# A change to a kernel

A Trainium2 kernel in raw Bass. Each change is traced through the code before it is run; then its result is given, and at the end why.

## The inputs

From the reference program:

~~~python
kernel_name = 'mk_decoder_postln_d1_seqx_r4_99ec3c'
~~~

The reference program's inputs, by name, type and shape:

~~~text
x: float32 [4, 1024, 256]
ctx_768: float32 [4, 64, 192]
mask_BxS2_bf1: bool [4, 64]
L0_attn_norm1_w: float32 [256]
L0_attn_norm2_w: float32 [256]
L0_attn_in_proj_w: float32 [1024, 256]
L0_attn_in_proj_b: float32 [1024]
L0_attn_conv_w: float32 [512, 1, 4]
L0_attn_conv_b: float32 [512]
L0_attn_x_proj_w: float32 [96, 512]
L0_attn_dt_proj_w: float32 [512, 64]
L0_attn_dt_proj_b: float32 [512]
L0_attn_A_log: float32 [512, 16]
L0_attn_D_ssm: float32 [512]
L0_attn_out_proj_w: float32 [256, 512]
L0_attn_out_proj_b: float32 [256]
L0_attn_proj_write_w: float32 [256, 256]
L0_attn_proj_read_w: float32 [256, 256]
L0_attn_decay: float32 []
L0_xattn_Wq: float32 [256, 256]
L0_xattn_Wk: float32 [192, 256]
L0_xattn_Wv: float32 [192, 256]
L0_xattn_Wo: float32 [256, 256]
L0_ffn_Wg: float32 [256, 8]
L0_ffn_bg: float32 [8]
L0_ffn_W1: float32 [8, 256, 1024]
L0_ffn_b1: float32 [8, 1024]
L0_ffn_W2: float32 [8, 1024, 256]
L0_ffn_b2: float32 [8, 256]
L0_ffn_gamma: float32 [256]
L0_ffn_beta: float32 [256]
~~~

## The kernel

This version passes the check below. Parts that the changes do not touch are left out, as marked.

~~~python
from contextlib import ExitStack
import numpy as np
import concourse.bass as bass
from concourse import mybir
ALU = mybir.AluOpType
ACT = mybir.ActivationFunctionType
AX = mybir.AxisListType
F32 = mybir.dt.float32
BF16 = mybir.dt.bfloat16
I32 = mybir.dt.int32
U32 = mybir.dt.uint32
U8 = mybir.dt.uint8
# ... lines 13 to 27 left out
def decoder_layer(nc, x, ctxT, ctx_mask, norm1_w, norm2_w, in_wT, in_b, conv_w, conv_b, xp_wT, dt_wT, dt_b,
# ... lines 29 to 43 left out
    HALF = T // 2
    JT = HALF // P
# ... lines 46 to 73 left out
    with ExitStack() as ctx:
# ... lines 75 to 150 left out
        xd = carve(HALF)
# ... lines 152 to 244 left out
        consts_step = sem("consts_step")
        consts_ready = sem("consts_ready")
        dve_setup = sem("dve_setup")
        act_setup = sem("act_setup")
        squares = sem("squares")
        root = sem("root")
        inverse = sem("inverse")
        inv_std = sem("inv_std")
        normed = sem("normed")
        tap0_ready = sem("tap0_ready")
        conv_step = sem("conv_step")
        xm_ready = sem("xm_ready")
        soft_abs = sem("soft_abs")
        soft_exp = sem("soft_exp")
        soft_log = sem("soft_log")
        small_found = sem("small_found")
        slope_ready = sem("slope_ready")
        cubic_step = sem("cubic_step")
        series_step = sem("series_step")
        gate_ready = sem("gate_ready")
        replaced = sem("replaced")
        dt_ready = sem("dt_ready")
        dtu_ready = sem("dtu_ready")
        b_by_act = sem("b_by_act")
        b_by_pool = sem("b_by_pool")
        da_ready = sem("da_ready")
        dbu_full = sem("dbu_full")
        scanned = sem("scanned")
        c_stored = sem("c_stored")
        c_loaded = [sem(f"c_loaded{q}") for q in range(4)]
        carried = sem("carried")
        c_weighed = sem("c_weighed")
        summed = sem("summed")
        y_kept = sem("y_kept")
        diag_ready = sem("diag_ready")
        xb_ready = sem("xb_ready")
        sum01 = sem("sum01")
        base_ready = sem("base_ready")
        ln_stats = sem("ln_stats")
        ln_done = sem("ln_done")
        blocks_ready = sem("blocks_ready")
        score_max = sem("score_max")
        expo = sem("expo")
        sum_inv = sem("sum_inv")
        route_step = sem("route_step")
        gap_exp = sem("gap_exp")
        routed = sem("routed")
        steps_ready = sem("steps_ready")
        xs_zeroed = sem("xs_zeroed")
        xs_sorted = sem("xs_sorted")
        xs_loaded = sem("xs_loaded")
        w_ready = [sem("w_ready0"), sem("w_ready1")]
        tileT_full = sem("tileT_full")
        tileT_ready = sem("tileT_ready")
        hid_full = sem("hid_full")
        hid_ready = sem("hid_ready")
        gelu_ready = sem("gelu_ready")
        turn_full = sem("turn_full")
        hidT_ready = sem("hidT_ready")
        y_full = sem("y_full")
        y_ready = sem("y_ready")
        y_stored = sem("y_stored")
        picked_in = [sem(f"picked_in{q}") for q in range(B)]
        x2_stored = sem("x2_stored")
        x2_first = sem("x2_first")
        x2_middle = sem("x2_middle")
        eps_ready = sem("eps_ready")
        expert_ready = sem("expert_ready")
        fin_step = sem("fin_step")
        fin_root = sem("fin_root")
        stored = sem("stored")
        waits_passed = sem("waits_passed")
        CONSTS = 10
        CHUNKS = NS * KI
        ITEMS = 8
        GROUPS = B // 2
        RUN = ITEMS * CHUNKS
        TAIL = 60
        DA_SLOTS, H_SLOTS, C_SLOTS = 6, 8, 4
        FILL_BANKS = 2
# ... lines 325 to 346 stand in the diff
        for g0 in range(GROUPS):
            for slot_at in range(-1, ITEMS + 1):
                for r in range(CHUNKS):
                    for name, times, shift, by, later in STAGES:
                        if r in times and 0 <= slot_at + shift < ITEMS:
                            now = (g0 * (ITEMS + 2) + slot_at) * CHUNKS + r
                            assert not drained_by[by] or drained_by[by][-1] <= now + later
                            assert len(bg_jobs) < 2 or bg_jobs[-2][2] <= now + 1
                            drained_by[by].append(now + later)
                            bg_at[name, g0 * ITEMS + slot_at + shift, times.index(r)] = (len(bg_jobs), len(drained_by[by]))
                            bg_jobs.append((by, len(drained_by[by]), now + later))
        def filled(name, i, j):
            return bg_at[name, i, j][0] + 1
        def taken(name, i, j):
            return bg_at[name, i, j][1]
        def bg_bank(name, i, j):
            return FILL_BANKS + bg_at[name, i, j][0] % 2
        def alone(engine):
            engine.sem_inc(waits_passed, 1)
        def chunk(c):
            q, n, f = c // CHUNKS, c % CHUNKS // KI, c % KI
            return q, n, f
        def item_at(p):
            q = p // 2
            return p % 2, q, q // 2, q % 2
        def when(c):
            s, r = divmod(c, CHUNKS)
            items = [q if 0 <= q < ITEMS else None for q in (s - 1, s, s + 1, s + 2)]
            return (r, *items)
        order_d = [("score", 0, 0), ("score", 0, 1), ("score", 1, 0), ("score", 1, 1)]
        order_a = []
        for t in range(TT + 2):
            order_d += [("score", t + 2, n) for n in range(2) if t + 2 < TT]
            order_d += [("out", t - 1, 0)] if 1 <= t <= TT else []
            order_a += [("probs", t, n) for n in range(2) if t < TT]
            order_a += [("heads", t - 2, 0)] if t >= 2 else []
        assert len(order_d) == len(order_a) == 3 * TT
        def score_job(t, n):
            return order_d.index(("score", t, n))
        def out_job(t):
            return order_d.index(("out", t, 0))
        def probs_job(t, n):
            return order_a.index(("probs", t, n))
        def heads_job(t):
            return order_a.index(("heads", t, 0))
        GAP_STEP = NT + 1
        SEL_STEP = GAP_STEP + NT + 4
        FIN_NORM = 3 * TT + 1
        FIN_PER = TT + TT + 2 * FIN_NORM + 3
        batch_order = [0, B - 1] + list(range(1, B - 1))
        turn_order = [(k, 2 * q + half) for q in batch_order for half in range(2) for k in range(KD)]
        assert CH == 2 * B and x2_out.offset == x2[:, NT - TT:NT, :].offset
        block = ctx.enter_context(nc.Block())
        loads = [
            (in_w_sb[:, :, :], in_wT.rearrange("(k p) f -> p k f", p=P)),
            (out_w_sb[:, :, :], out_wT.rearrange("(k p) f -> p k f", p=P)),
            (xp_w_sb[:, :, :], xp_wT.rearrange("(k p) f -> p k f", p=P)),
            (dt_w_sb[:, :], dt_wT),
            (write_w_sb[:, :, :], write_wT.rearrange("(k p) f -> p k f", p=P)),
            (read_w_sb[:, :, :], read_wT.rearrange("(k p) f -> p k f", p=P)),
            (wq_sb[:, :, :], Wq.rearrange("(k p) f -> p k f", p=P)),
            (wo_sb[:, :, :], Wo.rearrange("(k p) f -> p k f", p=P)),
            (norm_sb[:, 0, :], norm1_w),
            (norm_sb[:, 1, :], norm2_w),
            (in_b_sb[:, :], in_b),
            (conv_w_sb[:, :, :], conv_w),
            (conv_b_sb[:, :], conv_b),
            (dt_b_sb[:, :], dt_b),
            (d_sb[:, :], D_ssm),
            (alog_sb[:, :, :], A_log),
            (out_b_sb[:, :], out_b.rearrange("(a n) -> a n", a=1).broadcast_to([P, D])),
            (lng[:, 0:1], decay.rearrange("(a n) -> a n", a=1).broadcast_to([P, 1])),
            (mask_u8[:, :, :], ctx_mask.rearrange("(a b) m -> a b m", a=1)),
            (wk_sb[:, :, :], Wk.rearrange("(c p) f -> p c f", p=CP)),
            (wv_sb[:, :, :], Wv.rearrange("(c p) f -> p c f", p=CP)),
            (wg_sb[:, :, :], Wg.rearrange("(k p) f -> p k f", p=P)),
            (bg_sb[:, :], bg.rearrange("(a n) -> a n", a=1).broadcast_to([P, E])),
            (gamma_sb[:, :], gamma.rearrange("(a n) -> a n", a=1).broadcast_to([P, D])),
            (beta_sb[:, :], beta.rearrange("(a n) -> a n", a=1).broadcast_to([P, D])),
        ] + [(ctx_sb[:, :, b, r * M:(r + 1) * M], ctxT[b].rearrange("(c p) m -> p c m", p=CP))
             for b in range(B) for r in range(2)]
        LOADED = 16 * len(loads)
        ZEROED = 16 * (-(-(TILES + 1) // 4) + (TILES - FEWEST) // 4)
        def load_expert(engine, e, r):
            one = bass.ds(e, 1)
            engine.dma_start(w1_sb[:, r, :, :], W1[one].rearrange("a (k p) f -> p (a k) f", p=P)).then_inc(w_ready[r], 16)
            engine.dma_start(w2_sb[:, r, :, :], W2[one].rearrange("a (k p) f -> p (a k) f", p=P)).then_inc(w_ready[r], 16)
            engine.dma_start(b1_sb[:, r, :], b1[one, :].broadcast_to([P, HID])).then_inc(w_ready[r], 16)
            engine.dma_start(b2_sb[:, r, :], b2[one, :].broadcast_to([P, D])).then_inc(w_ready[r], 16)
        def expert_tiles(engine, e):
            return (engine.value_load(bound[0:1, bass.ds(e, 1)], min_val=0, max_val=TILES - 1),
                    engine.value_load(bound[0:1, bass.ds(e + 1, 1)], min_val=2, max_val=TILES))
        @block.sync
        def _(sp):
            sp.sem_inc(x2_stored, 16)
            for u in range(2):
                sp.dma_start(xin[:, u, :, :], x[u].rearrange("(t p) d -> p t d", p=P)).then_inc(x_loaded[u], 16)
            for dst, src in loads[0::2]:
                sp.dma_start(dst, src).then_inc(w_loaded, 16)
            def keep_x2(b):
                sp.wait_ge(ln_done, b * (2 * TT) + 2 * TT)
                sp.dma_start(x2_dram[bass.ds(b * TT, TT)].rearrange("t p d -> p t d"), x2_out).then_inc(x2_stored, 16)
            sp.wait_ge(consts_ready, 1)
            rows = xs_dram.rearrange("(p r) d -> p (r d)", p=P)
            for c in range(-(-(TILES + 1) // 4)):
                lo, hi = c * 4 * D, min((c + 1) * 4 * D, (TILES + 1) * D)
                sp.dma_start(rows[:, lo:hi], zeros[:, 0:hi - lo]).then_inc(xs_zeroed, 16)
            rows = ys_dram[FEWEST * P:TILES * P, :].rearrange("(p r) d -> p (r d)", p=P)
            for c in range((TILES - FEWEST) // 4):
                sp.dma_start(rows[:, c * 4 * D:(c + 1) * 4 * D], zeros[:, :]).then_inc(xs_zeroed, 16)
            def store_c(i):
                sp.wait_ge(bg_by_act, taken("xd", i, 0))
                sp.dma_start(c_dram[i * NS:(i + 1) * NS, :], xd[R + NS:R + 2 * NS, :]).then_inc(c_stored, 16)
            def keep_o2(i, j):
                u, q, m, h = item_at(i % ITEMS)
                sp.wait_ge(bg_by_dve, taken("mo", i, j))
                sp.dma_start(o2_dram[u, h * JT + j], o2_tile[:, j % 2, :]).then_inc(o2_stored[j % 2], 16)
            for g0 in range(GROUPS):
                i0 = g0 * ITEMS
                store_c(i0)
                for v in range(ITEMS * NS):
                    q, n = divmod(v, NS)
                    i = i0 + q
                    if n == 11 and q + 1 < ITEMS:
                        store_c(i + 1)
                    if n >= 12 and q - 1 >= 4:
                        keep_o2(i - 1, n - 12)
                    if n == 0:
                        sp.wait_ge(c_stored, 16 * (i + 1))
                    if v >= C_SLOTS:
                        sp.wait_ge(c_weighed, g0 * RUN + (v - C_SLOTS + 1) * KI)
                    sp.dma_start(c_rows[:, v % C_SLOTS, :], c_dram[i * NS + n:i * NS + n + 1, :].broadcast_to([P, HALF]))\
                      .then_inc(c_loaded[v % C_SLOTS], 16)
                for j in range(JT):
                    keep_o2(i0 + ITEMS - 1, j)
                for u in range(2):
                    b = g0 * 2 + u
                    if u == 0:
                        for r in range(2):
                            sp.wait_ge(o2_stored[r], 16 * (g0 + 1) * ITEMS)
                    else:
                        sp.wait_ge(act_drained, job_a(b - 1, "oT", 2 * KD) + RING)
                        sp.wait_ge(base_ready, b * 2)
                    sp.dma_start(o2, o2_dram[u].rearrange("t p d -> p t d")).then_inc(o2_again, 16)
                    if u == 1:
                        sp.wait_ge(ln_done, b * 2 * TT)
                    sp.dma_start(base, x[b].rearrange("(t p) d -> p t d", p=P)).then_inc(x_again, 16)
                    if u == 1:
                        keep_x2(b - 1)
                    sp.wait_ge(sum01, b + 1)
                    if b + 2 < B:
                        sp.dma_start(xin[:, u, :, :], x[b + 2].rearrange("(t p) d -> p t d", p=P)).then_inc(x_loaded[u], 16)
                if g0 + 1 < GROUPS:
                    keep_x2(g0 * 2 + 1)
            sp.wait_ge(x2_stored, 16 * B)
            sp.wait_ge(ln_done, B * 2 * TT)
            sp.dma_start(x2[:, 0:TT, :], x2_dram[0:TT].rearrange("t p d -> p t d")).then_inc(x2_first, 16)
            sp.dma_start(x2[:, TT:NT - TT, :], x2_dram[TT:NT - TT].rearrange("t p d -> p t d")).then_inc(x2_middle, 16)
            sp.wait_ge(xs_sorted, 16 * 2 * NT)
            sp.wait_ge(routed, 1)
            sp.dma_start(tile_in, xs_dram[0:P, :]).then_inc(xs_loaded, 16)
            tiles = sp.value_load(bound[0:1, E:E + 1], min_val=FEWEST, max_val=TILES)
            with sp.Fori(0, tiles) as i:
                sp.wait_ge(tileT_full, i + 2)
                sp.wait_ge(xs_loaded, i * 16 + 16)
                alone(sp)
                sp.dma_start(tile_in, xs_dram[bass.ds(i * P + P, P), :]).then_inc(xs_loaded, 16)
            out_v = out.rearrange("b (t p) d -> p (b t) d", p=P)
            for q in range(B):
                sp.wait_ge(fin_step, FIN_PER * (q + 1))
                sp.dma_start(out_v[:, q * TT:(q + 1) * TT, :], acc[:, q * TT:(q + 1) * TT, :]).then_inc(stored, 16)
            sp.wait_ge(stored, 16 * B)
        @block.gpsimd
        def _(pool):
            pool.memset(zeros[:, :], 0.0).then_inc(consts_ready, 1)
            pool.memset(ident[:, :], 0.0).then_inc(consts_step, 1)
            pool.memset(ones[:, :], 1.0).then_inc(consts_ready, 1)
            pool.memset(headmask[:, :], 1.0 / float(HD) ** 0.5).then_inc(consts_step, 1)
            pool.memset(pairmask[:, :], 1.0).then_inc(consts_step, 1)
            pool.memset(below[:, :], 1.0).then_inc(consts_step, 1)
            pool.iota(iota_i, pattern=[[1, T]], base=-1, channel_multiplier=-1).then_inc(consts_ready, 1)
            pool.iota(expert_i[:, :], pattern=[[1, E]], base=0, channel_multiplier=0).then_inc(consts_ready, 1)
            pool.wait_ge(consts_step, 4)
            pool.affine_select(out=below[:, :], in_=below[:, :], compare_op=ALU.is_ge, fill=0.0, base=-1,
                               pattern=[[1, P]], channel_multiplier=-1).then_inc(consts_ready, 1)
            pool.affine_select(out=ident[:, :], in_=ident[:, :], compare_op=ALU.not_equal, fill=1.0, base=0,
                               pattern=[[-1, P]], channel_multiplier=1).then_inc(consts_ready, 1)
            pool.affine_select(out=headmask[:, :], in_=headmask[:, :], compare_op=ALU.is_ge, fill=0.0, base=0,
                               pattern=[[-HD, 8]], channel_multiplier=1).then_inc(consts_step, 1)
            pool.wait_ge(consts_step, 5)
            pool.affine_select(out=headmask[:, :], in_=headmask[:, :], compare_op=ALU.is_ge, fill=0.0, base=HD - 1,
                               pattern=[[HD, 8]], channel_multiplier=-1).then_inc(consts_ready, 1)
            pool.affine_select(out=pairmask[:, 0:1], in_=pairmask[:, 0:1], compare_op=ALU.is_ge, fill=0.0,
                               base=M - 1, pattern=[[0, 1]], channel_multiplier=-1).then_inc(consts_ready, 1)
            pool.affine_select(out=pairmask[:, 1:2], in_=pairmask[:, 1:2], compare_op=ALU.is_ge, fill=0.0,
                               base=-M, pattern=[[0, 1]], channel_multiplier=1).then_inc(consts_ready, 1)
            pool.wait_ge(act_setup, 5)
            pool.affine_select(out=strip[:, :], in_=strip[:, :], compare_op=ALU.is_ge, fill=0.0, base=-1,
                               pattern=[[1, T]], channel_multiplier=-1).then_inc(consts_ready, 1)
            for g0 in range(GROUPS):
                i0 = g0 * ITEMS
                def add_bias(i):
                    u, q, m, h = item_at(i - i0)
                    rows = xin[:, u, h * JT:(h + 1) * JT, :]
                    pool.tensor_tensor(rows, rows, out_b_sb[:, :].unsqueeze(1).broadcast_to([P, JT, D]), ALU.add)\
                        .then_inc(xb_ready, 1)
                def normalise(i):
                    u, q, m, h = item_at(i - i0)
                    if i == i0:
                        pool.wait_ge(x2_stored, g0 * 32 + 16)
# ... lines 557 to 570 left out
                def spread_b(v):
                    q, n = divmod(v, NS)
                    i = i0 + q
                    if n == 0:
                        pool.wait_ge(bg_by_act, taken("uT", i, KI - 1))
                        pool.wait_ge(bg_by_act, taken("bcT", i, 0))
# ... lines 577 to 580 left out
                def weigh_c(c):
                    q, n, f = chunk(c)
                    v = c // KI
                    if f == 0:
                        pool.wait_ge(c_loaded[v % C_SLOTS], 16 * (g0 * ITEMS * NS // C_SLOTS + v // C_SLOTS + 1))
# ... lines 586 to 596 left out
                for c in range(-2 * CHUNKS, RUN + TAIL):
                    r, k, s, p, p2 = when(c)
                    if (c + 6) % KI == 0 and 0 <= (c + 6) // KI < ITEMS * NS:
# ... lines 600 to 602 left out
                    if s is not None and s < 4 and r == XB:
                        add_bias(i0 + s)
                    if p is not None and r == NORM:
                        normalise(i0 + p)
                    if p is not None and r in CUBIC:
                        soften(i0 + p, CUBIC.index(r))
                for u in range(2):
                    b = g0 * 2 + u
                    pool.wait_ge(x_again, b * 16 + 16)
                    if u == 0:
                        pool.wait_ge(bg_by_dve, taken("mo", i0 + ITEMS - 1, JT - 1))
# ... lines 614 to 654 left out
        def _(act):
# ... lines 656 to 671 left out
            def turned(b, stage, dst, scale=None, shift=0, halves_first=True):
                for j in range(2 * KD):
                    k, half = (j % KD, j // KD) if halves_first else (j // 2, j % 2)
                    kw = {} if scale is None else {"scale": scale[:, k:k + 1]}
# ... lines 676 to 680 left out
            for g0 in range(GROUPS):
                i0 = g0 * ITEMS
# ... lines 683 to 762 left out
                for c in range(-2 * CHUNKS, RUN + TAIL):
# ... lines 764 to 766 left out
                    for j in range(JS):
                        if (c + 6 - j) % KI == 0 and 0 <= (c + 6 - j) // KI < ITEMS * NS:
                            spread_b((c + 6 - j) // KI, j)
                    if k is not None and r == KEEP_Y:
                        keep_y(i0 + k)
                    if p2 is not None and r in SQUARE:
                        square(i0 + p2, SQUARE.index(r))
                    if p is not None and r - 1 in XNT:
                        j = XNT.index(r - 1)
# ... lines 776 to 778 left out
                    if p is not None and r - 1 in IN:
                        last_tap(i0 + p, IN.index(r - 1))
                    if s is not None and r - 1 in GATE:
                        f = GATE.index(r - 1)
                        if f == 0 and s >= 1:
                            act.wait_ge(bg_by_dve, taken("turn", i0 + s - 1, JT - 1))
                        bg_drain("gate", i0 + s, f, gate[:, f, :], ACT.Identity, bias=in_b_sb[:, KI + f:KI + f + 1])
                    if p is not None and r == SILU:
                        silu_conv(i0 + p)
                    if k is not None and r == SILU:
                        silu_gate(i0 + k)
                    if p is not None and r - 1 in XD:
                        i = i0 + p
                        act.wait_ge(c_stored, 16 * i)
                        bg_drain("xd", i, 0, xd[0:R + 2 * NS, :], rows=R + 2 * NS)
                    if p is not None and r - 1 in BCT:
                        i = i0 + p
                        act.wait_ge(bg_full, filled("bcT", i, 0))
                        act.activation(bc[:, p % 2, :, :], psD[:, bg_bank("bcT", i, 0), 0:JT * 2 * NS]
                                       .rearrange("p (t c) -> p t c", t=JT), ACT.Copy).then_inc(bg_by_act, 1)
                    if p is not None and r - 1 in Z:
                        decline(i0 + p, Z.index(r - 1))
                    if p is not None:
                        for f in range(KI):
                            if r == SLOPE[f]:
                                slope(i0 + p, f)
                    if r == LOGS:
                        if p is not None:
                            logarithms(i0 + p)
                        if p2 is not None:
                            log_rms(i0 + p2)
                    if p2 is not None and r == RMS:
                        find_rms(i0 + p2)
                    if p is not None and r - 1 in UT:
                        i, f = i0 + p, UT.index(r - 1)
# ... lines 814 to 876 left out
        def _(pe):
# ... lines 878 to 881 left out
            def turn(b, stage, src, ready=None, first=0):
                for j in range(2 * KD):
                    k, half = j % KD, j // KD
                    if ready is not None and k == 0:
# ... lines 886 to 913 left out
            for g0 in range(GROUPS):
                i0 = g0 * ITEMS
# ... lines 916 to 920 left out
                def turn_y(i, j):
                    pe.wait_ge(y_kept, i * JT + j + 1)
                    claim_bg("turn", i, j)
                    for f in range(KI):
                        mm = pe.transpose(psD[:, bg_bank("turn", i, j), f * P:(f + 1) * P], yT[:, j, f * P:(f + 1) * P], ident[:, :])
                    mm.then_inc(bg_full, 1)
                def leave(i, j):
                    claim_bg("mo", i, j)
                    pe.wait_ge(bg_by_dve, taken("turn", i, j))
                    product(psD[:, bg_bank("mo", i, j), 0:D], [(y[:, j % 2, f, :], out_w_sb[:, f, :]) for f in range(KI)])\
                        .then_inc(bg_full, 1)
                def turn_xn(i, k):
                    pe.wait_ge(normed, (i + 1) * JT)
                    claim_bg("xnT", i, k)
                    for t in range(JT):
                        mm = pe.transpose(psD[:, bg_bank("xnT", i, k), t * P:(t + 1) * P], xn[:, t, k * P:(k + 1) * P], ident[:, :])
                    mm.then_inc(bg_full, 1)
                def project_in(name, i, f, column):
                    pe.wait_ge(bg_by_act, taken("xnT", i, KD - 1))
                    claim_bg(name, i, f)
                    product(psD[:, bg_bank(name, i, f), :],
                            [(in_w_sb[:, k, column * P:(column + 1) * P], xnT[:, i % 2, k, :]) for k in range(KD)])\
                        .then_inc(bg_full, 1)
                def project_x(i):
                    claim_bg("xd", i, 0)
                    for k in range(KI):
                        pe.wait_ge(xm_ready, i * KI + k + 1)
                        mm = pe.matmul(psD[0:R + 2 * NS, bg_bank("xd", i, 0), :], xp_w_sb[:, k, :], xm[:, k, :],
                                       start=k == 0, stop=k == KI - 1)
                    mm.then_inc(bg_full, 1)
                def turn_bc(i):
                    claim_bg("bcT", i, 0)
                    pe.wait_ge(bg_by_act, taken("xd", i, 0))
                    for t in range(JT):
                        mm = pe.transpose(psD[:, bg_bank("bcT", i, 0), t * 2 * NS:(t + 1) * 2 * NS],
                                          xd[R:R + 2 * NS, t * P:(t + 1) * P], ident[R:R + 2 * NS, R:R + 2 * NS])
                    mm.then_inc(bg_full, 1)
                def project_dt(i, f):
                    claim_bg("z", i, f)
                    pe.matmul(psD[:, bg_bank("z", i, f), :], dt_w_sb[:, f * P:(f + 1) * P], xd[0:R, :],
                              start=True, stop=True).then_inc(bg_full, 1)
                def turn_u(i, f):
                    pe.wait_ge(dtu_ready, i * KI + f + 1)
                    claim_bg("uT", i, f)
                    for t in range(JT):
                        mm = pe.transpose(psD[:, bg_bank("uT", i, f), t * P:(t + 1) * P], dtu[:, f, t * P:(t + 1) * P], ident[:, :])
                    mm.then_inc(bg_full, 1)
                def fill(c):
                    if c % KI == 0:
                        pe.wait_ge(b_by_act, JS * (g0 * ITEMS * NS + c // KI + 1))
                        pe.wait_ge(b_by_pool, g0 * ITEMS * NS + c // KI + 1)
                    if c >= FILL_BANKS:
                        pe.wait_ge(scanned, g0 * RUN + c - FILL_BANKS + 1)
                    for j in range(JT):
                        mm = pe.transpose(psD[:, c % FILL_BANKS, j * P:(j + 1) * P],
                                          g[:, (c // KI) % 2, j, c % KI * P:(c % KI + 1) * P], ident[:, :])
                    mm.then_inc(dbu_full, 1)
                def open_y(i):
                    for j in range(JT):
                        if i > i0:
                            pe.wait_ge(y_kept, (i - 1) * JT + j + 1)
                        for f in range(KI):
                            mm = pe.matmul(psA[:, j, f * P:(f + 1) * P], xm[:, f, j * P:(j + 1) * P], diag_d[:, f, :],
                                           start=f == 0, stop=False, skip_group_check=True)
                        mm.then_inc(opened, 1)
                def add_y(c):
                    q, n, f = chunk(c)
                    if c % CHUNKS == 0:
                        open_y(i0 + q)
                    pe.wait_ge(c_weighed, g0 * RUN + c + 1)
                    for j in range(JT):
                        mm = pe.matmul(psA[:, j, f * P:(f + 1) * P], h_ring[:, c % H_SLOTS, j * P:(j + 1) * P], ident[:, :],
                                       is_transpose=True, start=False, stop=n == NS - 1, skip_group_check=True)
                    mm.then_inc(summed, 1)
                claim_a(job_a(2 * g0, "oT", 0) + RING - 1)
                claim_d(job_d(2 * g0, "mem", 0) + RING - 1)
                if g0 == 0:
                    pe.wait_ge(diag_ready, KI)
                for c in range(-2 * CHUNKS, RUN + TAIL):
                    r, k, s, p, p2 = when(c)
                    if 0 <= c + FILL_AHEAD < RUN:
                        fill(c + FILL_AHEAD)
                    if 0 <= c - SUM_AFTER < RUN:
                        add_y(c - SUM_AFTER)
                    if k is not None and r in MO:
                        leave(i0 + k, MO.index(r))
                    if p is not None and r in XNT:
                        turn_xn(i0 + p, XNT.index(r))
                    if p is not None and r in IN:
                        project_in("in", i0 + p, IN.index(r), IN.index(r))
                    if p is not None and r in XD:
# ... lines 1012 to 1021 stand in the diff
                        project_in("gate", i0 + s, GATE.index(r), KI + GATE.index(r))
                pe.wait_ge(bg_by_dve, taken("mo", i0 + ITEMS - 1, JT - 1))
                for u in range(2):
                    b = g0 * 2 + u
                    pe.wait_ge(o2_again, b * 16 + 16)
                    turn(b, "oT", o2)
                    pe.wait_ge(act_drained, job_a(b, "oT", 2 * KD) + RING)
                    pe.wait_ge(blocks_ready, b * 3 + 1)
                    for j in range(TT // 2):
                        claim_a(job_a(b, "v", j))
                        token_rows(bank_a("v", j), psA, 2 * j, oT[:, :, 1:T + 1], write_w_sb, KD).then_inc(act_full, 1)
                    for j, (i, half) in enumerate(MEM_S):
                        lo, hi = max(P * i, half * HALF), (half + 1) * HALF
                        claim_d(job_d(b, "mem", j))
                        product(psD[:, bank_d("mem", j), 0:hi - lo],
                                [(oT[:, k, P * i:P * i + P], oT[:, k, 1 + lo:1 + hi]) for k in range(KD)]).then_inc(dve_full, 1)
                    pe.wait_ge(act_drained, job_a(b, "v", TT // 2) + RING)
                    pe.wait_ge(dve_drained, job_d(b, "mem", len(MEM_S)) + RING)
                    for j in range(2 * KD):
                        k, half = j // 2, j % 2
                        claim_a(job_a(b, "rT", j))
                        tiles = [i for i in range(TT) if (i, half) in MEM_S]
                        for i in tiles:
                            lo, hi = max(P * i, half * HALF), (half + 1) * HALF
                            at0 = sm_first[(i, half)]
                            mm = pe.matmul(psA[:, bank_a("rT", j), lo - half * HALF:HALF], v_sb[:, i, k * P:(k + 1) * P],
                                           sm_flat[:, at0:at0 + hi - lo], start=i == 0, stop=i == tiles[-1])
                        mm.then_inc(act_full, 1)
                    pe.wait_ge(act_drained, job_a(b, "rT", 2 * KD) + RING)
                    for j in range(TT // 2):
                        claim_d(job_d(b, "rp", j))
                        token_rows(bank_d("rp", j), psD, 2 * j, rT, read_w_sb, KD).then_inc(dve_full, 1)
                    turn(b, "xaT", xa, ln_done, b * (2 * TT))
                    for j in range(2 * KD):
                        f, half = j // 2, j % 2
                        if f == 0:
                            pe.wait_ge(act_drained, job_a(b, "xaT", (half + 1) * KD) + RING)
                        claim_a(job_a(b, "qT", j))
                        product(psA[:, bank_a("qT", j), :], [(wq_sb[:, k, f * P:(f + 1) * P],
                                xaT[:, k, half * HALF:(half + 1) * HALF]) for k in range(KD)]).then_inc(act_full, 1)
                    pe.wait_ge(act_drained, job_a(b, "qT", 2 * KD) + RING)
                    pe.wait_ge(blocks_ready, b * 3 + 3)
                    def scores(t):
                        for n in range(2):
                            j = score_job(t, n)
                            claim_d(job_d(b, "score", j))
                            bank = psD[:, bank_d("score", j), :]
                            pe.matmul(bank, qT[:, n, t * P:(t + 1) * P], kblk[:, n, :, :].rearrange("p h m -> p (h m)"),
                                      start=True, stop=False)
                            pe.matmul(bank.rearrange("p (h m) -> p h m", h=8), mask_ones[:, :], mask_row[0:1, bass.ds(b, 1), :].broadcast_to([1, 8, M]),
                                      start=False, stop=True).then_inc(dve_full, 1)
                    def turn_probs(t):
                        for n in range(2):
                            j = probs_job(t, n)
                            pe.wait_ge(expo, b * (2 * TT) + (2 * t + n + 1))
                            claim_a(job_a(b, "probs", j))
                            for q in range(4):
                                mm = pe.transpose(psA[:, bank_a("probs", j), q * P:(q + 1) * P],
                                                  prob[:, t % 4, n, q * P:(q + 1) * P], ident[:, :])
                            mm.then_inc(act_full, 1)
                    def weigh(t):
                        j = out_job(t)
                        claim_d(job_d(b, "score", j))
                        pe.wait_ge(act_drained, job_a(b, "probs", probs_job(t, 1)) + 1 + RING)
                        for q in range(HEADS // 2):
                            mm = pe.matmul(psD[:, bank_d("score", j), q * 2 * VW:(q + 1) * 2 * VW],
                                           probT[:, t % 4, q // 4, (q % 4) * P:(q % 4 + 1) * P],
                                           vblk[:, q, :, :].rearrange("p h d -> p (h d)"), start=True, stop=True)
                        mm.then_inc(dve_full, 1)
                    def turn_heads(t):
                        j = heads_job(t)
                        pe.wait_ge(dve_drained, job_d(b, "score", out_job(t)) + 1 + RING)
                        claim_a(job_a(b, "probs", j))
                        for k in range(KD):
                            mm = pe.transpose(psA[:, bank_a("probs", j), k * P:(k + 1) * P],
                                              att[:, t % 2, k * P:(k + 1) * P], ident[:, :])
                        mm.then_inc(act_full, 1)
                    scores(0)
                    scores(1)
                    for t in range(TT + 2):
# ... lines 1102 to 1121 left out
            def logits(q):
                j = batch_order.index(q)
# ... lines 1124 to 1197 left out
        def _(dve):
# ... lines 1199 to 1269 left out
            for g0 in range(GROUPS):
                i0 = g0 * ITEMS
# ... lines 1272 to 1274 left out
                def gate_y(i, j):
                    if j == 0:
                        dve.wait_ge(gate_ready, KI * (i + 1))
                    bank = bg_wait("turn", i, j)
                    dve.tensor_tensor(y[:, j % 2, :, :], bank.rearrange("p (k t) -> p k t", k=KI),
                                      gate[:, :, j * P:(j + 1) * P], ALU.mult).then_inc(bg_by_dve, 1)
                def leave(i, j):
# ... lines 1282 to 1288 left out
                    else:
                        earlier = g0 * ITEMS + (i - i0 - 4) * 2 + j // 2
# ... lines 1291 to 1351 left out
                for c in range(-2 * CHUNKS, RUN + TAIL):
# ... lines 1353 to 1355 left out
                    if p is not None and r == 0 and item_at(p)[3] == 1:
# ... lines 1357 to 1359 left out
                    if k is not None and r - 1 in MO:
                        leave(i0 + k, MO.index(r - 1))
                    if p is not None:
                        for f in range(KI):
                            for tap in range(TAPS - 1):
                                if r == IN[f] + 4 - tap:
                                    convolve(i0 + p, f, tap)
                        if r - 2 in Z:
                            add_dt_b(i0 + p, Z.index(r - 2))
                    if k is not None and r - 1 in TURN:
                        gate_y(i0 + k, TURN.index(r - 1))
                    if p is not None:
                        for f in range(KI):
                            if r == SMALL[f]:
                                find_small(i0 + p, f)
                            if r == SERIES[f]:
                                expand(i0 + p, f)
                            if r == REPLACE[f]:
                                replace(i0 + p, f)
                            if r == FINISH[f]:
                                finish_dt(i0 + p, f)
                            if r == TIMES[f]:
# ... lines 1382 to 1608 left out
~~~

## The check

Each version is built for the chip and then run in the instruction-level simulator with its race detector on. The run must end, and the outputs must be finite and agree with the reference within bounds. A version can fail by a data race, a semaphore race, a deadlock, NaN or inf, wrong values, a read of memory that it has not written, or a refusal by the build. The simulator fills memory that was never written with NaN and refuses most reads of bytes that still belong to an earlier tile.

## Change 1, to the kernel above

~~~diff
--- before.py
+++ after.py
@@ -325,22 +325,21 @@
         FILL_AHEAD, SUM_AFTER, DECAY_AHEAD, WEIGH_AFTER = 2, 6, 4, 4
         XB, NORM, KEEP_Y = 1, 1, 6
         XNT = [3, 4]
-        SQUARE = [4, 5, 8, 9]
-        IN = [7, 9, 11, 13]
-        SILU = 19
-        XD, BCT = [22], [24]
-        Z = [25, 27, 29, 31]
-        SLOPE, LOGS, RMS = [33, 33, 40, 41], 34, 36
-        SMALL = [33, 34, 35, 36]
-        CUBIC = [35, 36, 42, 43]
-        SERIES = [37, 38, 44, 45]
-        REPLACE, FINISH, TIMES = [38, 39, 45, 46], [39, 40, 46, 47], [40, 41, 47, 48]
-        UT = [43, 44, 50, 51]
-        TURN = [32, 35, 38, 41]
-        MO = [34, 37, 40, 43]
-        GATE = [46, 48, 52, 54]
+        IN = [6, 9, 12, 15]
+        SQUARE = [8, 11, 14, 17]
+        SILU = 21
+        XD, BCT = [23], [25]
+        TURN, MO = [24, 25, 27, 29], [26, 27, 29, 31]
+        Z = [29, 31, 33, 35]
+        SLOPE, LOGS, RMS = [33, 35, 43, 44], 38, 40
+        SMALL = [34, 36, 40, 46]
+        CUBIC = [35, 37, 45, 46]
+        SERIES = [38, 39, 47, 49]
+        REPLACE, FINISH, TIMES = [41, 42, 48, 50], [43, 44, 51, 52], [45, 46, 53, 54]
+        GATE = [38, 40, 42, 44]
+        UT = [47, 48, 55, 56]
         STAGES = (("mo", MO, -1, "dve", 1), ("xnT", XNT, 1, "act", 1), ("in", IN, 1, "dve", 4),
-                  ("xd", XD, 1, "act", 1), ("bcT", BCT, 1, "act", 1), ("z", Z, 1, "dve", 2), ("turn", TURN, -1, "dve", 1),
+                  ("xd", XD, 1, "act", 1), ("bcT", BCT, 1, "act", 1), ("turn", TURN, -1, "dve", 1), ("z", Z, 1, "dve", 2),
                   ("uT", UT, 1, "act", 1), ("gate", GATE, 0, "act", 1))
         bg_at, drained_by = {}, {"act": [], "dve": []}
         bg_jobs = []
@@ -1012,10 +1011,10 @@
                         project_x(i0 + p)
                     if p is not None and r in BCT:
                         turn_bc(i0 + p)
+                    if k is not None and r in TURN:
+                        turn_y(i0 + k, TURN.index(r))
                     if p is not None and r in Z:
                         project_dt(i0 + p, Z.index(r))
-                    if k is not None and r in TURN:
-                        turn_y(i0 + k, TURN.index(r))
                     if p is not None and r in UT:
                         turn_u(i0 + p, UT.index(r))
                     if s is not None and r in GATE:
~~~

### Trace

1. The diff, in order.
   - Hunk 1 renumbers the chunk positions of the background stages: `IN`, `SQUARE`, `SILU`, `XD`, `BCT`, `Z`, the softplus steps, `GATE` and `UT`. `IN`, `XD`, `BCT`, `Z`, `GATE` and `UT` use PSUM banks 2 and 3 of `psD`, with `bg_full`, `bg_by_act` and `bg_by_dve`.
   - Hunk 1 moves `TURN` from 32, 35, 38, 41 to 24, 25, 27, 29, and `MO` from 34, 37, 40, 43 to 26, 27, 29, 31. These touch `y`, `gate`, `o2_tile`, `o2_stored` and `o2_dram`.
   - Hunk 1 also puts "turn" before "z" in `STAGES`.
   - Hunk 2 puts `turn_y` before `project_dt` on TensorE.

2. Sizes. `n == 11` and `keep_o2(i - 1, n - 12)` with four `j` values agree with NS = 16, JT = 4, KI = 4. So CHUNKS = 64 and RUN = 512. The largest new position is 56 and `TAIL` is 60, so no stage falls off the end. The last `leave` on VectorE is at r = 32.

3. Do the build's asserts hold? The jobs in steady order, with drain time in brackets: xnT 3 (4), 4 (5); in 6 (10), 9 (13), 12 (16), 15 (19); xd 23 (24); turn0 24 (25); bcT 25 (26), turn1 25 (26); mo0 26 (27); mo1 27 (28), turn2 27 (28); mo2 29 (30), turn3 29 (30), z0 29 (31); mo3 31 (32), z1 31 (33); z2 33 (35); z3 35 (37); gate 38 to 44 (39 to 45); uT 47, 48, 55, 56.
   - VectorE drains rise: 10, 13, 16, 19, 25, 26, 27, 28, 28, 30, 30, 31, 32, 33, 35, 37. ScalarE drains rise too.
   - Two-back test at its tightest: z0 at 29 looks at mo2, drained at 30 <= 30. mo0 at 26 looks at bcT, 26 <= 27. z1 at 31 looks at z0, 31 <= 32.
   Both asserts hold.

4. Does queue order match job order? TensorE prints `leave`, `turn_xn`, `project_in`, `project_x`, `turn_bc`, `turn_y`, `project_dt`, `turn_u`, gate. This is the new `STAGES` order, so hunk 2 matches hunk 1. On VectorE at r = 28, `leave` (mo1) precedes `gate_y` (turn2). At r = 30, mo2 precedes turn3. z0 comes at 31, mo3 at 32 and z1 at 33. The counts agree.

5. Is `y[:, j % 2]` overwritten early? `gate_y` j = 2 at r = 28 follows VectorE's `leave` j = 0 at r = 27. That drain needs mo0 full, so TensorE has finished reading slot 0. j = 3 at r = 30 follows mo1 at r = 28. Closed.

6. Is `gate` overwritten early? ScalarE's first gate drain, at r = 39, has `act.wait_ge(bg_by_dve, taken("turn", i0 + s - 1, JT - 1))`, which VectorE meets at r = 30. `silu_gate` at 21 precedes `gate_y` at 25, and `dve.wait_ge(gate_ready, KI * (i + 1))` covers it. Closed.

7. uT: the last `turn_u` is at 56 and its ScalarE drain at 57. `spread_b` for the next item begins at r = 58, since (58 + 6) = 64. It is tight, but in order.

8. The softplus steps: `decline` runs at 30, 32, 34, 36 and `LOGS` at 38. The slopes at 43 and 44 follow `REPLACE` 41 and 42. `expand` f = 1 (39) now precedes `replace` f = 0 (41), whereas before `replace` came first in r = 38. Whether a scratch is shared is in omitted lines, so this stays open and carries no verdict.

9. `o2_tile`: its two slots are emptied by SP through `keep_o2`. For items 4 to 7 of a group, VectorE's `leave` has `earlier = g0 * ITEMS + (i - i0 - 4) * 2 + j // 2`. This is the number of earlier stores of slot `j % 2`; the wait line after it is left out, but the count fits `o2_stored[j % 2]`, 16 per store, two per item. For i = 4, j = 2 it gives 1: the store of j = 0 must have landed. For j = 3 it also gives 1: the store of j = 1.

10. When does SP issue those stores? `if n >= 12 and q - 1 >= 4: keep_o2(i - 1, n - 12)`. For item 4, q = 5: j = 0 at n = 12 and j = 1 at n = 13. SP's earlier loads in the loop carry `sp.wait_ge(c_weighed, g0 * RUN + (v - C_SLOTS + 1) * KI)`.
    - Before j = 0: load v = 91 (n = 11) waits for (91 - 3) * 4 = 352, so chunks 0 to 351 weighed.
    - Before j = 1: load v = 92 waits for (92 - 3) * 4 = 356, so chunks 0 to 355.

11. Where is VectorE by then? Item 4 is `k` when s = 5.
    - Old code: `leave` j = 2 at r = 41, c = 361; j = 3 at r = 44, c = 364. Chunks 351 and 355 are long behind.
    - New code: j = 2 at r = 30, c = 350; j = 3 at r = 32, c = 352.
    Weighing a chunk multiplies its state in `h_ring`, which the scan, counted by `scanned`, makes on VectorE. `fill(c + 2)` on TensorE waits for `scanned` of chunk c, and the weighing trails by `WEIGH_AFTER` = 4, so VectorE scans chunk c in trip c. The scan call itself is in omitted lines.

12. Can VectorE get past? At c = 350 it has scanned at most chunk 350, a count of 351, while SP needs 352 before storing j = 0. VectorE's queue is strict FIFO per the Trainium skill's PSUM page, so the scan of 351 cannot pass the blocked `leave`. SP waits on the weighing, the weighing on the scan, the scan on `leave`, and `leave` on SP's store.
    If the scan ran one trip ahead, j = 2 would pass, but j = 3 at c = 352 needs chunk 355 scanned, three further on. The cycle closes there instead.

13. Could another store satisfy the count? `o2_stored[0]` is raised only by `keep_o2` in the printed lines, and items 0 to 3 use the other branch of `leave`. SP issues in program order, and its wait on `c_weighed` holds the later store. Nothing breaks the cycle.

14. Weighing. The job order, banks, `y` and `gate` all hold. For whether the version passes, the open question of step 8 needs no answer first, because the cycle in the first group's item 4 occurs on every schedule and stops the run before outputs exist. The forecast is a hang: VectorE's `leave` waits for an `o2_stored` that SP cannot yet issue.

Verdict before the run: it deadlocks (chance of passing: 6 in 100).

### Result

The version deadlocked.

~~~text
DeadlockException: Deadlock detected!
simulate(): machine quiescent with 21 timeline(s) still parked — deadlock:
  core 0 I-15644: parked on SemWait { wait: SyncWait { sync_type: semaphore, id: 112, ant_name: Some("bg_by_dve"), wait_mode: sem_ge_imm, wait_value: Some(90), wait_reg: None }, receive_overhead_ns: 29 }
  core 0 I-2079: parked on SemWait { wait: SyncWait { sync_type: semaphore, id: 145, ant_name: Some("scanned"), wait_mode: sem_ge_imm, wait_value: Some(352), wait_reg: None }, receive_overhead_ns: 35 }
  core 0 I-28867: parked on SemWait { wait: SyncWait { sync_type: semaphore, id: 104, ant_name: Some("o2_stored0"), wait_mode: sem_ge_imm, wait_value: Some(16), wait_reg: None }, receive_overhead_ns: 7 }
  core 0 I-297: parked on SemWait { wait: SyncWait { sync_type: semaphore, id: 152, ant_name: Some("c_weighed"), wait_mode: sem_ge_imm, wait_value: Some(352), wait_reg: None }, receive_overhead_ns: 0 }
  core 0 I-6963: parked on SemWait { wait: SyncWait { sync_type: semaphore, id: 110, ant_name: Some("bg_full"), wait_mode: sem_ge_imm, wait_value: Some(164), wait_reg: None }, receive_overhead_ns: 8 }
[cut]
~~~

## Trying a fix

Steps 10 to 13 found it: `o2_stored0` >= 16 is item 4's `leave` j = 2, and `c_weighed` >= 352 is SP's load v = 91 ahead of that store. The message is cut. SP must reach `keep_o2` sooner; n = 9 to 12 retains the new `MO`.

~~~diff
--- before.py
+++ after.py
@@ -469,6 +469,6 @@
                     if n == 11 and q + 1 < ITEMS:
                         store_c(i + 1)
-                    if n >= 12 and q - 1 >= 4:
-                        keep_o2(i - 1, n - 12)
+                    if 9 <= n < 13 and q - 1 >= 4:
+                        keep_o2(i - 1, n - 9)
                     if n == 0:
                         sp.wait_ge(c_stored, 16 * (i + 1))
~~~

For item 4, store j = 0 now follows load v = 88, which needs 340 chunks weighed, and j = 1 follows v = 89, which needs 344. Both lie behind `leave` j = 2 at c = 350. While SP waits, v = 88 is already loaded, whereas trip 350 weighs only about v = 86, so no opposite cycle forms. Four stores per item remain. Group tails and the left-out softplus scratch remain risks, since the run stopped before outputs. Chance of passing: 84 in 100.

The patched version passed the check.

The run confirms that the cycle is gone and that outputs agree, on the simulator only, not on a chip. The forecast's count of what trip 350 weighs rests on left-out lines, where `weigh_c` is called; the passing run agrees with it. The patch cures the fault: `MO` keeps its new places and no wait is dropped. It gives up some freedom on SP: from the load v = 89 on, and `store_c` at `n == 11` too, later work now queues behind the first stores. Moving `MO` far enough later would also break this cycle, but would undo part of the change.

## Why change 1 failed

The rule, from the code, is that a queue holds all later work behind a wait; the Trainium skill's PSUM page states strict FIFO for VectorE. A wait can end only if nothing that must come before the increment it waits for needs that engine's later work. Before the change, `leave` came late enough that the chunks SP needed were already scanned. A chip would hang too.

The trace in hindsight. The forecast of a hang was right, and steps 10 to 12 decided it.

Step 9 took the wait after `earlier` from a left-out line; the parked wait on `o2_stored0` confirms it. Step 11 inferred from left-out lines which trip scans a chunk; a scan still missing while VectorE is parked agrees. Step 13 relied on no left-out line raising `o2_stored[0]`, which the parked wait bears out.

Step 8's doubt about a shared scratch is not settled by the deadlock. The patched version keeps that order of `expand` and `replace`, and its simulator run raised no objection.

To carry over. When a change moves a wait earlier on one engine, or the increment it waits for later on another queue, recount where that increment is issued, and check that the waits ahead of it need nothing the blocked engine produces later.
